# Hybrid layer: attention, top-two routed experts, latent head attention, experts again

A Trainium2 kernel in raw Bass, and a series of changes to it. Each change is traced through the code, then its result is given.

The kernel runs attention over 8 sequences of 512 tokens, then a top-two routed expert stage, then a per-token attention across heads with latent keys and values, then the expert stage again. The 32 token tiles stay in X, and routing works on 8 groups of 4 tiles, with ranks and logits in the psG bank. Each expert stage gathers its rows by DMA, multiplies on PE, scatters results to rows_out, fetches them back into YC and adds them to X in `combine`. PE, ACT, DVE, Pool and SP each run their own loop, shifted by some tiles or steps against each other. Counting semaphores such as f_done, f_ysum, b_p2 and b_wv order the hand-overs between and within the engines.

## The inputs

The reference program's inputs, by name, type and shape:

~~~text
L0_attn_a_h: float32 [8, 512, 128]
L0_attn_a_Wqvk: float32 [128, 384]
L0_attn_a_Wo: float32 [128, 128]
L0_attn_b_Wq: float32 [128, 128]
L0_attn_b_bq: float32 [128]
L0_attn_b_Wdown: float32 [128, 32]
L0_attn_b_bdown: float32 [32]
L0_attn_b_Wup: float32 [32, 256]
L0_attn_b_bup: float32 [256]
L0_attn_b_Wout: float32 [128, 128]
L0_attn_b_bout: float32 [128]
L0_ffn_gate_w: float32 [128, 24]
L0_ffn_gate_b: float32 [24]
L0_ffn_w1: float32 [24, 128, 512]
L0_ffn_b1: float32 [24, 512]
L0_ffn_w2: float32 [24, 512, 128]
L0_ffn_b2: float32 [24, 128]
~~~

## The kernel

This version passes the check below. Parts that the changes do not touch are left out, as marked.

~~~python
import math
from contextlib import ExitStack
import concourse.bass as bass
from concourse import mybir
F32 = mybir.dt.float32
BF16 = mybir.dt.bfloat16
I32 = mybir.dt.int32
ALU = mybir.AluOpType
ACT = mybir.ActivationFunctionType
AX = mybir.AxisListType
P = 128
D = 128
BATCH, SEQ = 8, 512
TILES = BATCH * SEQ // P
TPB = SEQ // P
H, HD = 16, 8
QUADS = H // 4
UNITS = BATCH * QUADS
STEPS = 10
LAG = 15
AHEAD = 6
SPLIT_AHEAD = 2
PT_SLOTS = 2 * STEPS
QS_RING, KT_RING, V_RING = 4, 4, 12
RING = 2 * TPB
EPS = 1e-5
NEG = -1e30
SLOTS = 6
HEADW = 64
HALF = 64
K48 = SLOTS * HD
LATENT = 32
NE, FF = 24, 512
FC = FF // P
GT = 4
TOKENS = TILES * P
REGION = TOKENS + P
DUMMY = NE * REGION
ROW_W = D + 2
STEP = 8
READ_AT = 4
STEP_FIRST = 4
ROW_TILES = STEP * -(-((2 * TOKENS - NE) // P + NE) // STEP)
W2_EXPERTS = 6
SEND_LAG = 3
NOWHERE = 2 * 2 * TOKENS
def hybrid_layer(nc, h, Wqvk, Wo, gate_w, gate_b, w1, w2pack, b1, b2, Wq, bq, Wdown, bdown, Wup, bup, Wout, bout, out):
    ctx = ExitStack()
    with ctx:
        def sb(name, shape, dt=F32):
            return ctx.enter_context(nc.sbuf_tensor(name, shape, dt))
        def ps(name, shape, dt=F32):
            return ctx.enter_context(nc.psum_tensor(name, shape, dt))
        def sem(name):
            return ctx.enter_context(nc.semaphore(name))
        GROUPS = TILES // GT
        X = sb("X", [P, TILES, D])
        NHALF = sb("NHALF", [P, GT])
        ONE = sb("ONE", [P, 1])
        IDF = sb("IDF", [P, P])
        IDB = sb("IDB", [P, P], BF16)
        LA = sb("LA", [P, 2, P], BF16)
        RA = sb("RA", [P, HALF], BF16)
        LB = sb("LB", [P, 2, P], BF16)
        RB = sb("RB", [P, HALF], BF16)
        WQ = sb("WQ", [D, 3 * D])
        WO = sb("WO", [D, D])
        XN = sb("XN", [P, D])
        XT = sb("XT", [D, P])
        QK = sb("QK", [P, 2, 2, QUADS, TPB, 4 * HD])
        R1 = sb("R1", [P, 2, D])
        QS = sb("QS", [P, QS_RING, 4 * TPB, HEADW], BF16)
        KS = sb("KS", [P, 2, 4 * TPB, HEADW], BF16)
        QT = sb("QT", [P, 2, 2, TPB, P], BF16)
        QT2 = sb("QT2", [P, 2, 2, TPB, P], BF16)
        KT = sb("KT", [P, KT_RING, 2, TPB, P], BF16)
        V = sb("V", [P, V_RING, H, HD + 1])
        PX = sb("PX", [P, 2, 4, 4])
        NMP = sb("NMP", [P, 2, 2, TPB, 4])
        NM, NMH = NMP[:, :, 0], NMP[:, :, 1]
        PT = sb("PT", [P, PT_SLOTS, SEQ])
        OS = sb("OS", [P, 2, SEQ])
        RS = sb("RS", [P, 4 * TPB])
        WV = sb("WV", [P, TPB, D])
        WVT = sb("WVT", [D, TPB, P])
        XG = sb("XG", [P, 2, GT, 2, ROW_W])
        XGT = sb("XGT", [D, GT, P])
# ... lines 88 to 90 left out
        XS = spent_wv[:, 0:2 * D].rearrange("p (a d) -> p a d", a=2)
        XST = spent_wv[:, 2 * D:4 * D].rearrange("p (a t) -> p a t", a=2)
        GW = sb("GW", [D, NE])
        GB = sb("GB", [P, NE])
        ONER = sb("ONER", [1, P])
        UT = sb("UT", [P, P], BF16)
        ONESB = sb("ONESB", [P, P], BF16)
        STAT = sb("STAT", [P, GT, 6])
        MEAN = sb("MEAN", [P, RING, 2])
        RSD = sb("RSD", [P, RING])
        SHIFT = sb("SHIFT", [P, RING])
        STG = sb("STG", [P, GT, 6])
        MEG = sb("MEG", [P, GT, 2])
        RSG = sb("RSG", [P, GT])
        SHG = sb("SHG", [P, GT])
        RSG1 = sb("RSG1", [P, GT])
        IOTA_E = sb("IOTA_E", [P, NE])
        IOTA_J = sb("IOTA_J", [ROW_TILES, 1])
        DEST = sb("DEST", [P, TILES, 2], I32)
        FIRST = sb("FIRST", [P, GT, NE])
        RANKS = sb("RANKS", [P, GT, NE])
        MSK = sb("MSK", [P, GT, NE], BF16)
        TOP = sb("TOP", [P, 2, GT])
        TDIF = sb("TDIF", [P, GT])
        EXPD = sb("EXPD", [P, GT])
        EXP1 = sb("EXP1", [P, GT])
        RUN0 = sb("RUN0", [P, NE])
        RUN = sb("RUN", [P, NE])
        POS = sb("POS", [P, 2, GT, 2], I32)
        CE = sb("CE", [ROW_TILES, NE])
        TI = sb("TI", [ROW_TILES, NE], I32)
        TF = sb("TF", [ROW_TILES, NE])
        TEND = sb("TEND", [ROW_TILES, NE])
        ONES_E = sb("ONES_E", [ROW_TILES, NE])
        CMP = sb("CMP", [ROW_TILES, NE])
        ERF = sb("ERF", [ROW_TILES, 2])
        EJ = sb("EJ", [1, ROW_TILES], I32)
        RJ = sb("RJ", [1, ROW_TILES], I32)
# ... lines 129 to 131 left out
        YB = sb("YB", [P, 2, D])
        XI = sb("XI", [P, STEP, ROW_W])
        XI_I, XG_I = (x.bitcast(I32) for x in (XI[:, :, :], XG[:, :, :, :, :]))
        XIT = sb("XIT", [D, 2, P])
# ... lines 136 to 138 left out
        HT = QT[:, :, :, :, :].rearrange("p a g s t -> p (a g s t)").bitcast(F32).rearrange("p (a c t) -> p a c t", a=2, c=FC)
        WARM = sb("WARM", [P, 1])
        SETTLE = sb("SETTLE", [P, 1])
        Y = sb("Y", [P, 4, D])
        YC = in_keys.rearrange("p (a k t d) -> p a k t d", a=4, k=2, t=GT)
# ... lines 144 to 155 left out
        r_pow = sem("r_pow")
        r_rstd = sem("r_rstd")
        r_more = sem("r_more")
        f_eps = sem("f_eps")
        r_eps = sem("r_eps")
        bf_pow = sem("bf_pow")
        br_pow = sem("br_pow")
# ... lines 163 to 196 left out
        rows_in = nc.dram_tensor("rows_in", [(NE + 1) * REGION, ROW_W], F32, kind="Internal").ap()
        rows_out = nc.dram_tensor("rows_out", [2 * TOKENS, D], F32, kind="Internal").ap()
        rows_out_v = rows_out.rearrange("(k t p) d -> p k t d", p=P, k=2)
        R_LINKS = 15
        E_LINKS = 10
        BQ_W = sb("BQ_W", [D, D])
        BQ_B = sb("BQ_B", [1, D])
        BD_W = sb("BD_W", [D, LATENT])
        BD_B = sb("BD_B", [LATENT, 1])
        BU_W = sb("BU_W", [LATENT + 1, 2 * D])
        BO_W = sb("BO_W", [D, D])
        BO_B = sb("BO_B", [1, D])
        LT = sb("LT", [LATENT + 1, 2, P])
        QKR = in_keys[:, 0:16 * D].rearrange("p (a b h d) -> p a b h d", a=RING, b=2, h=H)
        VB = spent_qk[:, 0:8 * D].rearrange("p (a h d) -> p a h d", a=RING, h=H)
        PROD = weights[:, 8 * FF:16 * FF].rearrange("p (a h g d) -> p a h g d", a=2, h=H, g=H)
        ATT = spent_qk[:, 12 * D:16 * D].rearrange("p (a h g) -> p a h g", a=2, h=H)
        AMX = sb("AMX", [P, 2, H])
        spent_qs = QS[:, :, :, :].rearrange("p r t c -> p (r t c)").bitcast(F32)
        PROD2 = [x.rearrange("p (g h d) -> p g h d", g=H, h=H) for x in (weights[:, 16 * FF:20 * FF], spent_qs)]
        ASUM = sb("ASUM", [P, H])
        ARS = sb("ARS", [P, 2, H])
        BWV = spent_o[:, 4 * D:6 * D].rearrange("p (a d) -> p a d", a=2)
        BWVT = spent_o[:, 6 * D:8 * D].rearrange("p (a t) -> p a t", a=2)
# ... lines 221 to 232 left out
        b_max = sem("b_max")
        b_ex = sem("b_ex")
        b_p2 = sem("b_p2")
        b_red2 = sem("b_red2")
        b_sum = sem("b_sum")
        b_rs = sem("b_rs")
        b_wv = sem("b_wv")
# ... lines 240 to 248 left out
        def choice(at, *shape):
            n = math.prod(shape)
            x = psG[:, at:at + n]
            return x if len(shape) == 1 else x.rearrange("p (a b) -> p a b", a=shape[0])
        LG, CAND = choice(0, GT, NE), choice(9 * NE, GT, NE)
        O1H = [FIRST, choice(13 * NE, GT, NE)]
        TOP2, IDX, POSF = choice(17 * NE, GT), choice(GT * NE, GT), choice(GT * NE, GT, 2)
        psXI, psH, psY = banks[0:2], banks[2:4], banks[4:6]
        psP, psF, psS = banks[0:2], banks[2], banks[4:6]
        EX = [banks[i][:, 0:H * H].rearrange("p (h g) -> p h g", h=H) for i in (3, 6)]
        x_in = [sem(f"x_in{b}") for b in range(BATCH)]
        w_in = sem("w_in")
        const_a = sem("const_a")
# ... lines 262 to 293 left out
        x1_done = sem("x1_done")
        out_sent = sem("out_sent")
        const_v = sem("const_v")
        h_v = h.rearrange("b (t p) d -> p (b t) d", p=P)
        out_v = out.rearrange("b (t p) d -> p (b t) d", p=P)
        block = ctx.enter_context(nc.Block())
        def wait(eng, semaphore, n):
            if not isinstance(n, int) or n > 0:
                eng.wait_ge(semaphore, n)
        def exists(T):
            return not isinstance(T, int) or 0 <= T < TILES
        def routed(n):
            return not isinstance(n, int) or 0 <= n < TILES // GT
        STATS_J = {5: 0, 6: 1, 7: 2, 8: 3, 10: 4, 11: 5}
        NORM_J = {13: 0, 14: 1, 17: 2, 18: 3}
        TURN_J, COPY_J, SECOND_J, LOGITS_J, EXP_J, RANKS_J = 20, 21, 22, 23, 35, 36
        TOP_J = {24: 0, 25: 1, 26: 2, 27: 3, 28: 4, 29: 5, 30: 6, 31: 7, 32: 8, 33: 9, 34: 10, 35: 11}
        ROWS_J = {37: 0, 38: 1, 40: 2, 41: 3}
        SENDS = {11: ((0, 0), (0, 1), (1, 0)), 12: ((1, 1), (2, 0)), 13: ((2, 1), (3, 0), (3, 1))}
        LN_J = {2: 0, 4: 1, 5: 2, 6: 3, 8: 4, 10: 5}
        def over_steps(slot):
            for n in range(-(AHEAD + 1) * STEPS, (UNITS + 9) * STEPS):
                slot(n, n // STEPS, n % STEPS)
        def unit(u):
            return 0 <= u < UNITS
        def ready(u):
# ... lines 320 to 324 left out
        def ffn_consts_pool(pool):
# ... lines 326 to 340 left out
            pool.iota(XI_I[:, :, D + 1], pattern=[[0, STEP]], base=NOWHERE, channel_multiplier=0).then_inc(f_const, 1)
        def empty_rows(sp, ph, c):
            places = rows_in.rearrange("(e r) w -> e r w", r=REGION)
            chunk = P * STEP
            for e in range(0, NE, 6):
                sp.dma_start(places[e:e + 6, c * chunk:(c + 1) * chunk, :].rearrange("e (p a) w -> p e (a w)", p=P),
                             XI[:, :, :].rearrange("p a w -> p (a w)").unsqueeze(1).broadcast_to([P, 6, STEP * ROW_W])
                             ).then_inc(f_empty[c], 16)
            if c == GROUPS // 2 - 1:
                sp.dma_start(places[:, TOKENS:REGION, :].rearrange("e p w -> p e w")[:, 0:NE],
                             XI[:, 0:1, :].broadcast_to([P, NE, ROW_W])).then_inc(f_empty[c], 16)
                if ph == 0:
                    sp.dma_start(rows_in[DUMMY:DUMMY + P, :], XI[:, 0, :]).then_inc(f_empty[c], 16)
        def emptied(eng, ph, c):
            last = c == GROUPS // 2 - 1
            eng.wait_ge(f_empty[c], 16 * ((4 + last) * (ph + 1) + last))
        def ffn_consts_sp(sp):
            sp.dma_start(GW[:, :], gate_w).then_inc(f_w_in, 16)
            sp.dma_start(GB[:, :], gate_b.broadcast_to([P, NE])).then_inc(f_w_in, 16)
            sp.wait_ge(f_const, 11)
            for c in range(GROUPS // 2):
                empty_rows(sp, 0, c)
        def tiles_at(x, T, count=1):
            return x[:, bass.ds(T, count), :]
        def row_at(x, T):
            return x[:, bass.ds(T, 1), :].rearrange("p a d -> p (a d)")
# ... lines 367 to 380 left out
        def deviation(pool, n, stats, rsd, shift, var_done, power_done, done):
            pool.wait_ge(var_done, n + 1)
            pool.tensor_scalar(rsd, stats[:, :, 1], EPS, None, ALU.add).then_inc(power_done, 1)
            pool.tensor_scalar(shift, stats[:, :, 0], -1.0, None, ALU.mult).then_inc(power_done, 1)
            pool.wait_ge(power_done, n * 3 + 2)
# ... lines 386 to 425 left out
        def route_normalize(act, n, par, T0, t):
            if t == 0:
                wait(act, r_scat[par], 16 * GT * (n - par))
                act.wait_ge(r_rstd, n + 1)
            a = act.activation(XG[:, par, t, 0, 0:D], row_at(X, T0 + t), ACT.Identity, scale=RSG[:, t:t + 1],
                               bias=SHG[:, t:t + 1])
            if t == GT - 1:
                a.then_inc(r_xg, 1)
# ... lines 434 to 436 left out
        def route_transpose(pe, n, par):
            pe.wait_ge(r_xg, n + 1)
            wait(pe, r_pos, n)
            for t in range(GT):
                mm = pe.transpose(psG[:, t * P:(t + 1) * P], XG[:, par, t, 0, 0:D], IDF[:, :])
            mm.then_inc(r_xT, 1)
# ... lines 443 to 445 left out
        def route_second(act, n, par):
            act.wait_ge(r_xg, n + 1)
            act.activation(XG[:, par, :, 1, 0:D], XG[:, par, :, 0, 0:D], ACT.Copy).then_inc(r_xg2, 1)
        def route_logits(pe, n):
            pe.wait_ge(r_xTc, n + 1)
            for t in range(GT):
                mm = pe.matmul(psG[:, t * NE:(t + 1) * NE], XGT[:, t, :], GW[:, :], start=True, stop=True)
            mm.then_inc(r_lg, 1)
# ... lines 454 to 464 left out
        def route_top(dve, n, i):
# ... lines 466 to 487 left out
            if i == 11:
                dve.wait_ge(r_link, R_LINKS * n + 12)
                dve.tensor_tensor(MSK[:, :, :], O1H[0][:, :, :], O1H[1][:, :, :], ALU.add).then_inc(r_mask, 1)
        def route_exp(act, n):
            act.wait_ge(r_top, n + 1)
            act.activation(EXPD[:, :], TDIF[:, :], ACT.Exp).then_inc(r_exp, 1)
        def route_ranks(pe, n):
            pe.wait_ge(r_mask, n + 1)
            ranks = psG[:, GT * NE:(2 * GT + 1) * NE].rearrange("p (t e) -> p t e", e=NE)
            pe.matmul(ranks[:, 0:GT], UT[:, :], MSK[:, :, :], start=True, stop=False, skip_group_check=True)
            for b in range(GT):
                mm = pe.matmul(ranks[:, b + 1:GT + 1], ONESB[:, :], MSK[:, b:b + 1, :].broadcast_to([P, GT - b, NE]),
                               start=False, stop=(b == GT - 1), skip_group_check=True)
            mm.then_inc(r_rank, 1)
        def route_rows(dve, n, par, i):
            wait(dve, r_link, R_LINKS * n + 12 + min(i, 3))
            if i == 0:
                dve.wait_ge(r_rank, n + 1)
                ranks = psG[:, GT * NE:2 * GT * NE].rearrange("p (t e) -> p t e", e=NE)
                dve.tensor_tensor(CAND[:, :, :], ranks, over_t(RUN[:, :]), ALU.add)
                dve.tensor_tensor(RANKS[:, :, :], ranks, over_t(RUN[:, :]), ALU.add).then_inc(r_link, 1)
                dve.wait_ge(r_exp, n + 1)
                dve.tensor_scalar(EXP1[:, :], EXPD[:, :], 1.0, None, ALU.add).then_inc(r_g1, 1)
            if i == 1:
                dve.tensor_tensor(RUN[:, :], RUN[:, :], psG[:, 2 * GT * NE:(2 * GT + 1) * NE], ALU.add)
# ... lines 513 to 515 left out
                dve.wait_ge(r_g1, n + 1)
                dve.reciprocal(XG[:, par, :, 0, D], EXP1[:, :]).then_inc(r_g2, 1)
            if i == 2:
                for k in range(2):
# ... lines 520 to 595 left out
        def fetch(eng, ph, g, k):
            buffers = len(f_yc[ph])
            before = ph * GROUPS + max(g + 1 - buffers, 0)
            if before > 0:
                eng.wait_ge(f_done, before)
            eng.dma_start(YC[:, 4 - buffers + g % buffers, k, :, :],
                          rows_out_v[:, k, g * GT:(g + 1) * GT, :]).then_inc(f_yc[ph][g % buffers], 16)
        def experts_sp(sp, ph):
# ... lines 604 to 625 left out
            def send_group(g):
                sp.wait_ge(f_done, GROUPS + g + 1)
                sp.dma_start(out_v[:, g * GT:(g + 1) * GT, :], X[:, g * GT:(g + 1) * GT, :]).then_inc(out_sent, 16)
            for i in range(STEP):
                sp.wait_ge(f_ys[i], 16 * (ROW_TILES // STEP) * (ph + 1))
            for g in range(GROUPS):
                fetch(sp, ph, g, 0)
                if ph == 0:
                    fetch(sp, ph, g, 1)
                    if 3 <= g <= GROUPS // 2 + 2:
                        sp.wait_ge(f_refill, 2)
                        empty_rows(sp, 1, g - 3)
                if ph == 1 and g >= SEND_LAG:
                    send_group(g - SEND_LAG)
            if ph == 1:
                for g in range(GROUPS - SEND_LAG, GROUPS):
                    send_group(g)
        def experts_pool(pool, ph):
            base = ph * ROW_TILES
            def body(j, u):
                pool.wait_ge(f_y, base + j + 1)
                wait(pool, e_settled, base + j)
                pool.tensor_tensor(SETTLE[:, 0:1], ONE[:, :], ONE[:, :], ALU.mult).then_inc(e_settled, 1)
                pool.indirect_dma_start(out=rows_out, out_offset=bass.IndirectOffsetOnAxis(ap=XI_I[:, u, D + 1:D + 2], axis=0),
                                        in_=Y[:, u % 4, :], in_offset=None, bounds_check=2 * TOKENS - 1,
                                        oob_is_err=False).then_inc(f_ys[u], 16)
            over_rows(body)
            if ph == 0:
# ... lines 654 to 676 left out
        def experts_pe(pe, ph):
            base = ph * ROW_TILES
            def turn(j, u):
                pe.wait_ge(f_load[u], per_buffer(ph, j, 2))
                pe.transpose(psXI[u % 2][:, 0:P], XI[:, u, 0:D], IDF[:, :]).then_inc(f_xiT, 1)
            def up(j, u):
                pe.wait_ge(f_xit, base + j + 1)
                for c in range(FC):
                    mm = pe.matmul(psH[u % 2][:, c * P:(c + 1) * P], W1[:, u, c * P:(c + 1) * P], XIT[:, u % 2, :],
                                   start=True, stop=True)
                mm.then_inc(f_up, 1)
            def down(j, u):
                e = tile_number(j)
                if j + 1 >= ROW_TILES:
                    pe.wait_ge(f_y, base + j - 1)
                pe.wait_ge(f_gelu, base + j + 1)
                for c in range(FC):
                    mm = pe.matmul(psY[u % 2][:, 0:D], HT[:, u % 2, c, :],
                                   W2[:, bass.ds(e, 1), c * D:(c + 1) * D].rearrange("p a d -> p (a d)"),
                                   start=(c == 0), stop=(c == FC - 1))
                mm.then_inc(f_down, 1)
            def body(j, u):
                if j + 1 < ROW_TILES:
                    up(j + 1, (u + 1) % STEP)
                if j + 2 < ROW_TILES:
                    turn(j + 2, (u + 2) % STEP)
                down(j, u)
            pe.wait_ge(e_flat, ph + 1)
            for i in range(2):
                mm = pe.matmul(psG[0:1, i * P:i * P + ROW_TILES], ERF[:, i:i + 1], IDF[0:ROW_TILES, 0:ROW_TILES],
                               start=True, stop=True)
            mm.then_inc(e_turned, 1)
            pe.wait_ge(e_tables, ph + 1)
            pe.wait_ge(w2_in, 16 * (NE // W2_EXPERTS + 1))
            turn(0, 0)
            turn(1, 1)
            up(0, 0)
            over_rows(body, read_ahead(pe, f"pe_expert{ph}", (EJ, NE - 1)))
        def combine(eng, ph, g, par):
# ... lines 716 to 718 left out
            y = YC[:, 4 - buffers + par]
            wait(eng, f_done, n)
            eng.wait_ge(f_yc[ph][par], (g - par) * (32 // buffers) + 32)
            eng.tensor_tensor(y[:, 0], y[:, 0], y[:, 1], ALU.add).then_inc(f_ysum, 1)
            eng.wait_ge(f_ysum, n + 1)
            eng.tensor_tensor(x, x, y[:, 0], ALU.add).then_inc(f_done, 1)
        def experts_dve(dve, ph):
            base = ph * ROW_TILES
# ... lines 727 to 729 left out
            def gated(j, u):
                e = tile_number(j)
                dve.wait_ge(f_down, base + j + 1)
                dve.tensor_tensor(YB[:, u % 2, :], psY[u % 2][:, 0:D], B2R[:, bass.ds(e * D, D)], ALU.add).then_inc(f_biased, 1)
                sent_before(dve, ph, j, 4)
                dve.wait_ge(f_biased, base + j + 1)
# ... lines 736 to 746 left out
        def over_eights(slot):
            for T in range(-3, TILES + 3 * GT):
                slot(T, T % RING, T // GT)
# ... lines 750 to 754 left out
        def attb_pool(pool):
            def products(T, s):
# ... lines 757 to 760 left out
                for a in range(0, H, heads):
                    pool.tensor_tensor(PROD[:, par, a:a + heads], q[:, a:a + heads].unsqueeze(2).broadcast_to([P, heads, H, HD]),
                                       k.unsqueeze(1).broadcast_to([P, heads, H, HD]), ALU.mult).then_inc(b_prod, 1)
            def slot(T, s, g):
                if exists(T + 1):
                    products(T + 1, (s + 1) % RING)
                if s % GT == 0 and 1 <= g + 1 < GROUPS:
                    group_power(pool, GROUPS + g + 1, (g + 1) % 2)
                if s % GT == 3 and routed(g - 1):
                    route_power(pool, GROUPS + g - 1)
                if s % GT == 0 and routed(g - 2):
                    route_numbers(pool, GROUPS + g - 2, g % 2, GT * (g - 2))
                if s % GT == 0 and 2 <= g + 2 < GROUPS:
                    combine(pool, 0, g + 2, g % 2)
                if s % GT == 1 and routed(g - 3):
                    route_settle(pool, GROUPS + g - 3)
                if s % GT > 0 and routed(g - 3):
                    rows = (((0, 0), (0, 1), (1, 0)), ((1, 1), (2, 0), (2, 1)), ((3, 0), (3, 1)))[s % GT - 1]
                    route_send(pool, GROUPS + g - 3, (g - 3) % 2, rows)
            group_power(pool, GROUPS, 0)
            over_eights(slot)
        def attb_pe(pe):
            def turn_in(T, s):
                pe.wait_ge(b_xs, T + 1)
                wait(pe, b_v, T - 1)
                pe.transpose(psP[s % 2][:, 0:P], XS[:, s % 2, :], IDF[:, :]).then_inc(b_xsT, 1)
            def queries(T, s):
                ps_ = psP[s % 2]
                pe.wait_ge(b_xst, T + 1)
                pe.matmul(ps_[:, 0:D], XST[:, s % 2, :], BQ_W[:, :], start=True, stop=False)
                pe.matmul(ps_[:, 0:D], ONER[:, :], BQ_B[:, :], start=False, stop=True)
                pe.matmul(ps_[0:LATENT, D:D + P], BD_W[:, :], XST[:, s % 2, :], start=True, stop=True).then_inc(b_ql, 1)
            def keys(T, s):
                pe.wait_ge(b_lat, T + 1)
                pe.matmul(psP[s % 2][:, 2 * D:4 * D], LT[:, s % 2, :], BU_W[:, :], start=True, stop=True).then_inc(b_kv, 1)
            def turn_out(T, s):
                pe.wait_ge(b_wv, T + 1)
                wait(pe, b_x, T)
                pe.transpose(psF[:, 0:P], BWV[:, s % 2, :], IDF[:, :]).then_inc(b_wvT, 1)
            def project_out(T, s):
                pe.wait_ge(b_wvt, T + 1)
                pe.matmul(psF[:, 0:D], BWVT[:, s % 2, :], BO_W[:, :], start=True, stop=False)
                pe.matmul(psF[:, 0:D], ONER[:, :], BO_B[:, :], start=False, stop=True).then_inc(b_o, 1)
            def total(T, s, half):
                if half == 0:
                    pe.wait_ge(b_p2, T + 1)
                    wait(pe, b_wv, T - 1)
                for v in range(half * H // 2, (half + 1) * H // 2):
                    mm = pe.matmul(psS[s % 2][:, 0:D], IDF[:, :], PROD2[s % 2][:, v, :, :], start=(v == 0), stop=(v == H - 1))
                if half == 1:
                    mm.then_inc(b_sum, 1)
            def slot(T, s, g):
                if s % GT == 0 and routed(g - 3):
                    route_ranks(pe, GROUPS + g - 3)
                if exists(T - 1):
                    total(T - 1, (s - 1) % RING, 0)
                if exists(T + 3):
                    turn_in(T + 3, (s + 3) % RING)
                if exists(T - 2):
                    turn_out(T - 2, (s - 2) % RING)
                if s % GT == 1 and routed(g - 2):
                    route_transpose(pe, GROUPS + g - 2, g % 2)
                if exists(T - 2):
                    project_out(T - 2, (s - 2) % RING)
                if exists(T + 3):
                    queries(T + 3, (s + 3) % RING)
                if exists(T - 1):
                    total(T - 1, (s - 1) % RING, 1)
                if exists(T + 3):
                    keys(T + 3, (s + 3) % RING)
                if s % GT == 1 and routed(g - 2):
                    route_logits(pe, GROUPS + g - 2)
            over_eights(slot)
        def attb_act(act):
            def turned_in(T, s):
                act.wait_ge(b_xsT, T + 1)
                act.activation(XST[:, s % 2, :], psP[s % 2][:, 0:P], ACT.Copy).then_inc(b_xst, 1)
            def latents(T, s):
                act.wait_ge(b_ql, T + 1)
                act.activation(LT[0:LATENT, s % 2, :], psP[s % 2][0:LATENT, D:D + P], ACT.Identity, bias=BD_B[:, :]).then_inc(b_lat, 1)
            def copies(T, s):
                ps_ = psP[s % 2]
                kv = ps_[:, 2 * D:4 * D].rearrange("p (h c) -> p h c", h=H)
                act.wait_ge(b_kv, T + 1)
                wait(act, b_prod, 4 * (T - 7))
                act.activation(QKR[:, s, 0], ps_[:, 0:D].rearrange("p (h c) -> p h c", h=H), ACT.Copy, scale=float(HD) ** -0.5).then_inc(b_qk, 1)
                act.activation(QKR[:, s, 1], kv[:, :, 0:HD], ACT.Copy).then_inc(b_qk, 1)
                wait(act, b_p2, T - 7)
                act.activation(VB[:, s], kv[:, :, HD:2 * HD], ACT.Copy).then_inc(b_v, 1)
            def normalize(T, s, g):
                if s % GT == 0:
                    act.wait_ge(f_rstd, GROUPS + g + 1)
                act.activation(XS[:, s % 2, :], row_at(X, T), ACT.Identity, scale=RSD[:, s:s + 1],
                               bias=SHIFT[:, s:s + 1]).then_inc(b_xs, 1)
            def exps(T, s):
                act.wait_ge(b_max, T + 1)
                wait(act, b_red2, T - 1)
                wait(act, b_p2, T - 1)
                for h in range(H):
                    a = act.activation(EX[s % 2][:, h, :], ATT[:, s % 2, h, :], ACT.Exp, bias=AMX[:, s % 2, h:h + 1])
                a.then_inc(b_ex, 1)
            def slot(T, s, g):
                if s % GT == 0 and routed(g - 3):
                    route_exp(act, GROUPS + g - 3)
                if s % GT == 2 and routed(g - 2):
                    keep_scaled(act, GROUPS + g - 2, GT * (g - 2))
                if exists(T):
                    exps(T, s)
                if exists(T + 2):
                    copies(T + 2, (s + 2) % RING)
                if exists(T + 3):
                    turned_in(T + 3, (s + 3) % RING)
                if exists(T - 2):
                    act.wait_ge(b_wvT, T - 1)
                    act.activation(BWVT[:, s % 2, :], psF[:, 0:P], ACT.Copy).then_inc(b_wvt, 1)
                if s % GT == 1 and routed(g - 2):
                    route_copy(act, GROUPS + g - 2)
                if exists(T + 3):
                    latents(T + 3, (s + 3) % RING)
                if exists(T + 4):
                    normalize(T + 4, (s + 4) % RING, g + 1)
                if s % GT == 0 and routed(g - 2):
                    for t in range(GT):
                        route_normalize(act, GROUPS + g - 2, g % 2, GT * (g - 2), t)
                if s % GT == 1 and routed(g - 2):
                    route_second(act, GROUPS + g - 2, g % 2)
            normalize(0, 0, 0)
            over_eights(slot)
        def attb_dve(dve):
            def tile_at(x, T):
                return x[:, bass.ds(T, 1), :].rearrange("p a d -> p (a d)")
            def slot(T, s, g):
                V = (s - 1) % RING
                if exists(T):
                    dve.wait_ge(b_prod, 4 * (T + 1))
                    wait(dve, b_ex, T - 1)
                    dve.tensor_reduce(ATT[:, s % 2], PROD[:, s % 2], AX.X, ALU.add).then_inc(b_att, 1)
                if exists(T):
                    dve.wait_ge(b_att, T + 1)
                    dve.tensor_reduce(AMX[:, s % 2, :], ATT[:, s % 2], AX.X, ALU.max, negate=True).then_inc(b_max, 1)
                if exists(T - 3):
                    dve.wait_ge(b_o, T - 2)
                    dve.tensor_tensor(tile_at(X, T - 3), tile_at(X, T - 3), psF[:, 0:D], ALU.add).then_inc(b_x, 1)
                if exists(T - 1):
                    dve.wait_ge(b_ex, T)
                    dve.tensor_reduce(ASUM[:, :], EX[V % 2], AX.X, ALU.add).then_inc(b_red2, 1)
                    wait(dve, b_sum, T - 2)
                    dve.tensor_tensor(PROD2[V % 2],
                                      EX[V % 2].rearrange("p h g -> p g h").unsqueeze(3).broadcast_to([P, H, H, HD]),
                                      VB[:, V].unsqueeze(2).broadcast_to([P, H, H, HD]), ALU.mult).then_inc(b_p2, 1)
                    dve.wait_ge(b_red2, T)
                    wait(dve, b_wv, T - 2)
                    dve.reciprocal(ARS[:, V % 2, :], ASUM[:, :]).then_inc(b_rs, 1)
                if exists(T - 2):
                    dve.wait_ge(b_sum, T - 1)
                    dve.wait_ge(b_rs, T - 1)
                    wait(dve, b_wvT, T - 3)
                    dve.tensor_tensor(BWV[:, s % 2, :].rearrange("p (h d) -> p h d", h=H),
                                      psS[s % 2][:, 0:D].rearrange("p (h d) -> p h d", h=H),
                                      ARS[:, s % 2, :].unsqueeze(2).broadcast_to([P, H, HD]), ALU.mult).then_inc(b_wv, 1)
                if s % GT == 0 and routed(g - 3):
                    for i in range(4):
                        route_rows(dve, GROUPS + g - 3, (g - 3) % 2, i)
                if s % GT == 1 and 1 <= g + 2 < GROUPS:
                    if g + 2 == 1:
                        combine(dve, 0, 1, 1)
                    dve.wait_ge(f_done, g + 3)
                    dve.wait_ge(b_xs, max(GT * (g + 1), 0))
                    for i in range(6):
# ... lines 930 to 992 left out
        def normalize(pool, T):
            r = T % RING
            if T % GT == 0:
                pool.wait_ge(f_rstd, T // GT + 1)
            wait(pool, xT_done, T)
            pool.tensor_scalar(XN[:, :], row_at(X, T), MEAN[:, r, 0:1], RSD[:, r:r + 1], ALU.subtract,
                               ALU.mult).then_inc(xn_done, 1)
# ... lines 1000 to 1066 left out
        def _(pe):
# ... lines 1068 to 1172 left out
            def slot(n, u, k):
                if unit(u):
                    scoresA(n, u, k)
                if 0 <= n - LAG < STEPS * UNITS:
                    scoresB(n - LAG, (n - LAG) // STEPS, (n - LAG) % STEPS)
                if unit(u - 2) and k in (0, 2, 4, 7):
                    pv(u - 2, (0, 2, 4, 7).index(k))
                if k == 1 and u % 4 == 2 and 0 <= (u - 6) // 4 < BATCH:
                    wv_transposes((u - 6) // 4)
                if k == 1 and unit(u - 1):
                    q2_transposes(u - 1)
                if k == 3 and unit(u + 1):
                    q_transposes(u + 1)
                if k == 3 and u % 4 == 2 and 0 <= (u - 6) // 4 < BATCH:
                    out_project((u - 6) // 4)
                if k == 5 and exists(u + AHEAD):
                    x_transpose(u + AHEAD)
                if k == 5 and unit(u + 1):
                    k_transposes(u + 1)
                if k == 6 and exists(u + AHEAD):
                    project(u + AHEAD)
                if k == 9 and unit(u - 2):
                    o_transposes(u - 2)
                for g, j in routes(n):
                    if j == TURN_J:
                        route_transpose(pe, g, g % 2)
                    if j == LOGITS_J:
                        route_logits(pe, g)
                    if j == RANKS_J:
                        route_ranks(pe, g)
            pe.wait_ge(f_const, 11)
            pe.wait_ge(f_w_in, 32)
            pe.wait_ge(const_ready, 26)
            pe.wait_ge(w_in, 32)
# ... lines 1207 to 1209 left out
            experts_pe(pe, 0)
            pe.wait_ge(b_w_in, 16 * 8)
            pe.wait_ge(f_y, ROW_TILES)
            attb_pe(pe)
            pe.wait_ge(b_x, TILES)
            experts_pe(pe, 1)
        @block.scalar
        def _(act):
            def xT_copy(T):
                act.wait_ge(xT_done, T + 1)
                act.activation(XT[:, :], psM[:, 0:P], ACT.Copy).then_inc(xT_copied, 1)
            def qkv_copy(T):
                b = T // TPB
                act.wait_ge(qkv_done, T + 1)
                wait(act, parts_done, 2 * QUADS * (b - 1))
                act.activation(QK[:, b % 2, :, :, T % TPB, :],
                               psM[:, :].rearrange("p (i q c) -> p i q c", i=4, q=QUADS)[:, 0:3:2], ACT.Copy).then_inc(qk_copied, 1)
                act.activation(V[:, T % V_RING, :, 0:HD], psM[:, D:2 * D].rearrange("p (h d) -> p h d", h=H),
                               ACT.Copy).then_inc(v_copied, 1)
            def qT_copy(u):
                act.wait_ge(qT_done, u + 1)
                act.activation(QT[:, u % 2], psT, ACT.Copy).then_inc(qT_copied, 1)
            def kT_copy(u):
                act.wait_ge(kT_done, u + 1)
                act.activation(KT[:, u % KT_RING], psT, ACT.Copy).then_inc(kT_copied, 1)
            def exps(m, u, k):
                if k == 0:
                    wait(act, pv_done, u - 1)
                act.wait_ge(scoresB_done, m + 1)
                act.activation(PT[:, m % PT_SLOTS, :], psB[m % 2][:, :], ACT.Exp, scale=float(D) ** -0.5).then_inc(exp_done, 1)
# ... lines 1240 to 1246 left out
            def slot(n, u, k):
                if 0 <= n - LAG < STEPS * UNITS:
                    exps(n - LAG, (n - LAG) // STEPS, (n - LAG) % STEPS)
                if k == 1 and u % 4 == 2 and 0 <= (u - 6) // 4 < BATCH:
                    wvT_copy((u - 6) // 4)
                if k == 3 and unit(u + 1):
                    qT_copy(u + 1)
                if k == 5 and exists(u + AHEAD):
                    xT_copy(u + AHEAD)
                if k == 5 and unit(u + 1):
                    kT_copy(u + 1)
                if k == 6 and exists(u + AHEAD):
                    qkv_copy(u + AHEAD)
                if k == 7 and unit(u - 2):
                    o_copy(u - 2)
                for g, j in routes(n):
                    if j in NORM_J:
                        route_normalize(act, g, g % 2, GT * g, NORM_J[j])
                    if j == COPY_J:
                        route_copy(act, g)
                    if j == SECOND_J:
                        route_second(act, g, g % 2)
                    if j == EXP_J:
                        route_exp(act, g)
# ... lines 1271 to 1276 left out
        def _(dve):
            def q2T_copy(u):
                dve.wait_ge(q2T_done, u + 1)
                dve.tensor_copy(QT2[:, u % 2], psT).then_inc(q2T_copied, 1)
            def maxes(n, u, k):
                bank, par = psA[n % 2], u % 2
                dve.wait_ge(scoresA_done, n + 1)
                if k < 4:
                    a = dve.tensor_reduce(NM[:, par, 3, k:k + 1], bank[:, :], AX.X, ALU.max, negate=True)
                elif k < 8:
                    a = dve.tensor_reduce(PX[:, par, k - 4, :], bank[:, :].rearrange("p (m t) -> p m t", m=4), AX.X, ALU.max)
                else:
                    a = dve.tensor_reduce(NM[:, par, 1, k - 8:4:2], bank[:, :].rearrange("p (m t) -> p m t", m=2), AX.X, ALU.max,
                                          negate=True)
                a.then_inc(max_done, 1)
            def m_parts(u):
                par, qs = u % 2, QS[:, u % QS_RING]
                m = NM[:, par].rearrange("p t h -> p (t h)")
                dve.wait_ge(max_done, STEPS * (u + 1))
                dve.tensor_reduce(NM[:, par, 2, :], PX[:, par, :, 0:3], AX.X, ALU.max, negate=True)
                dve.tensor_reduce(NM[:, par, 0, :], PX[:, par, :, 3:4], AX.X, ALU.max, negate=True).then_inc(nm_done, 1)
                dve.wait_ge(nm_done, u + 1)
                dve.wait_ge(qT_done, u + 1)
                dve.tensor_reduce(qs[:, :, K48], m.unsqueeze(2), AX.X, ALU.max).then_inc(m_hi_done, 1)
                dve.wait_ge(m_hi_done, 2 * u + 1)
                dve.tensor_reduce(NMH[:, par].rearrange("p t h -> p (t h)"), qs[:, :, K48:K48 + 1], AX.X, ALU.max,
                                  negate=True).then_inc(m_hi_done, 1)
                dve.wait_ge(m_hi_done, 2 * u + 2)
                with nc.allow_low_precision(reason="the rest of the maximum behind its first bf16 part"):
                    dve.tensor_reduce(qs[:, :, K48 + 1], NMP[:, par].rearrange("p i t h -> p (t h) i"), AX.X,
                                      ALU.add).then_inc(m_done, 1)
            def weigh(u):
                q = u % QUADS
                o = psM[:, :].rearrange("p (t j c) -> p t j c", t=TPB, j=4)
                rs = RS[:, :].rearrange("p (t j) -> p t j", t=TPB)
                dve.wait_ge(oT_done, u + 1)
                dve.reciprocal(rs, o[:, :, :, HD]).then_inc(rs_done, 1)
                dve.wait_ge(rs_done, u + 1)
                if q == 0:
                    wait(dve, wvT_done, u // QUADS)
                dve.tensor_tensor(WV[:, :, 32 * q:32 * q + 32].rearrange("p t (j d) -> p t j d", j=4), o[:, :, :, 0:HD],
                                  rs.unsqueeze(3).broadcast_to([P, TPB, 4, HD]), ALU.mult).then_inc(wv_done, 1)
            def add_attention(b):
                dve.wait_ge(wo_done, b + 1)
                dve.tensor_tensor(tiles_at(X, TPB * b, TPB), tiles_at(X, TPB * b, TPB),
                                  psM[:, :].rearrange("p (t c) -> p t c", t=TPB), ALU.add).then_inc(x1_done, 1)
            def slot(n, u, k):
                if k == 0 and unit(u - 3):
                    weigh(u - 3)
                if k == 2 and unit(u - 1):
                    q2T_copy(u - 1)
                if k == 4 and u % 4 == 2 and 0 <= (u - 6) // 4 < BATCH:
                    add_attention((u - 6) // 4)
                if unit(u):
                    maxes(n, u, k)
                if k == 9 and unit(u):
                    m_parts(u)
                for g in range(2, GROUPS):
                    j = n - STEPS * (4 * g - 9)
                    if j in LN_J:
                        if j == 2:
                            dve.wait_ge(x_in[g], 16)
                        if j == 5:
                            dve.wait_ge(f_rstd, g - 1)
                            dve.wait_ge(xn_done, GT * (g - 1))
                        group_stats(dve, g, GT * g, g % 2, LN_J[j])
                for g, j in routes(n):
                    if j in STATS_J:
                        if j == 5:
                            dve.wait_ge(x1_done, g + 1)
                        route_stats(dve, g, GT * g, STATS_J[j])
                    if j in TOP_J:
                        route_top(dve, g, TOP_J[j])
                    if j in ROWS_J:
                        route_rows(dve, g, g % 2, ROWS_J[j])
            dve.memset(psO[:, :], 0.0).then_inc(const_v, 1)
            dve.memset(V[:, :, :, HD], 1.0).then_inc(const_v, 1)
            dve.memset(LT[LATENT:LATENT + 1, :, :], 1.0).then_inc(b_const, 1)
            for g in range(2):
# ... lines 1356 to 1371 left out
_OUTS = [((BATCH, SEQ, D), 'float32')]
def kernel(**inputs):
# ... lines 1374 to 1399 left out
    for name, x in given.items():
        a = _np.ascontiguousarray(x)
        arrays[f"in_{name}_dram"] = a
        args.append(nc.dram_tensor(f"in_{name}_dram", a.shape, _mybir.dt.from_np(a.dtype), kind="ExternalInput").ap())
    for i, (shape, dtype) in enumerate(_OUTS):
        dt = _mybir.dt.from_np(_np.dtype(dtype))
        args.append(nc.dram_tensor(f"out_{i}_dram", shape, dt, kind="ExternalOutput").ap())
# ... lines 1407 to 1410 left out
~~~

## The check

Each version is built for the chip and then run in the instruction-level simulator with its race detector on. The run must end, and the outputs must be finite and agree with the reference within bounds. A version can fail by a data race (a PSUM bank conflict among them), a semaphore race, a deadlock, NaN or inf, wrong values, a read of memory that it has not written, or a refusal by the build. The simulator fills memory that was never written with NaN and refuses most reads of bytes that still belong to an earlier tile.

## Change 1, to the kernel above

~~~diff
--- before.py
+++ after.py
@@ -255,6 +255,7 @@
         TOP2, IDX, POSF = choice(17 * NE, GT), choice(GT * NE, GT), choice(GT * NE, GT, 2)
         psXI, psH, psY = banks[0:2], banks[2:4], banks[4:6]
         psP, psF, psS = banks[0:2], banks[2], banks[4:6]
+        psY2 = psS[1][:, :].rearrange("p (t d) -> p t d", t=GT)
         EX = [banks[i][:, 0:H * H].rearrange("p (h g) -> p h g", h=H) for i in (3, 6)]
         x_in = [sem(f"x_in{b}") for b in range(BATCH)]
         w_in = sem("w_in")
@@ -493,11 +494,12 @@
             act.activation(EXPD[:, :], TDIF[:, :], ACT.Exp).then_inc(r_exp, 1)
         def route_ranks(pe, n):
             pe.wait_ge(r_mask, n + 1)
-            ranks = psG[:, GT * NE:(2 * GT + 1) * NE].rearrange("p (t e) -> p t e", e=NE)
-            pe.matmul(ranks[:, 0:GT], UT[:, :], MSK[:, :, :], start=True, stop=False, skip_group_check=True)
-            for b in range(GT):
-                mm = pe.matmul(ranks[:, b + 1:GT + 1], ONESB[:, :], MSK[:, b:b + 1, :].broadcast_to([P, GT - b, NE]),
-                               start=False, stop=(b == GT - 1), skip_group_check=True)
+            for t in range(GT + 1):
+                out_ = psG[:, (GT + t) * NE:(GT + t + 1) * NE]
+                for b in range(t):
+                    mm = pe.matmul(out_, ONESB[:, :], MSK[:, b, :], start=(b == 0), stop=(t == GT and b == t - 1))
+                if t < GT:
+                    mm = pe.matmul(out_, UT[:, :], MSK[:, t, :], start=(t == 0), stop=True)
             mm.then_inc(r_rank, 1)
         def route_rows(dve, n, par, i):
             wait(dve, r_link, R_LINKS * n + 12 + min(i, 3))
~~~

The change rewrites route_ranks so that each column block of psG is built by its own run of matmuls over UT, ONESB and MSK, and adds an unused view psY2 of psS[1]. Two things are to be checked: whether each start=True in psG leaves the sums of finished blocks intact, and whether every block receives exactly the terms for its own tile and all earlier tiles.

The five blocks are columns `(GT + t) * NE` to `(GT + t + 1) * NE` of psG, 24 columns each, 96 to 216 together. `start=True` falls on five matmuls: the UT one of block 0, through `start=(t == 0)`, and the b = 0 one of blocks 1 to 4. The Trainium skill's PSUM page says such a matmul clears the has_written bits of the whole bank, not its data. Block t ends before block t + 1 opens, and no later matmul here names its columns, so its sums stay. Inside a block no second start falls, so its later matmuls find their bits set and add.

Block 0 takes UT with mask 0. Blocks 1 to 3 take ONESB with masks 0 to t - 1, then UT with mask t. Block 4 takes ONESB with masks 0 to 3. The removed lines gave each block the same terms. Matmuls complete in program order, so the r_rank increment on the fourteenth covers all of them before `route_rows` reads. No instruction uses psY2.

Verdict: it passes the check.

Result: the version passed the check.

## Change 2, on top of change 1

~~~diff
--- before.py
+++ after.py
@@ -156,6 +156,7 @@
         r_pow = sem("r_pow")
         r_rstd = sem("r_rstd")
         r_more = sem("r_more")
+        f_gather = sem("f_gather")
         f_eps = sem("f_eps")
         r_eps = sem("r_eps")
         bf_pow = sem("bf_pow")
@@ -214,7 +215,7 @@
         AMX = sb("AMX", [P, 2, H])
         spent_qs = QS[:, :, :, :].rearrange("p r t c -> p (r t c)").bitcast(F32)
         PROD2 = [x.rearrange("p (g h d) -> p g h d", g=H, h=H) for x in (weights[:, 16 * FF:20 * FF], spent_qs)]
-        ASUM = sb("ASUM", [P, H])
+        ASUM = sb("ASUM", [P, 2, H])
         ARS = sb("ARS", [P, 2, H])
         BWV = spent_o[:, 4 * D:6 * D].rearrange("p (a d) -> p a d", a=2)
         BWVT = spent_o[:, 6 * D:8 * D].rearrange("p (a t) -> p a t", a=2)
@@ -233,7 +234,6 @@
         b_max = sem("b_max")
         b_ex = sem("b_ex")
         b_p2 = sem("b_p2")
-        b_red2 = sem("b_red2")
         b_sum = sem("b_sum")
         b_rs = sem("b_rs")
         b_wv = sem("b_wv")
@@ -772,8 +772,6 @@
                     route_power(pool, GROUPS + g - 1)
                 if s % GT == 0 and routed(g - 2):
                     route_numbers(pool, GROUPS + g - 2, g % 2, GT * (g - 2))
-                if s % GT == 0 and 2 <= g + 2 < GROUPS:
-                    combine(pool, 0, g + 2, g % 2)
                 if s % GT == 1 and routed(g - 3):
                     route_settle(pool, GROUPS + g - 3)
                 if s % GT > 0 and routed(g - 3):
@@ -807,10 +805,19 @@
                 if half == 0:
                     pe.wait_ge(b_p2, T + 1)
                     wait(pe, b_wv, T - 1)
+                    if s % GT == 3 and T // GT + 3 < GROUPS:
+                        pe.wait_ge(f_done, T // GT + 4)
                 for v in range(half * H // 2, (half + 1) * H // 2):
                     mm = pe.matmul(psS[s % 2][:, 0:D], IDF[:, :], PROD2[s % 2][:, v, :, :], start=(v == 0), stop=(v == H - 1))
                 if half == 1:
                     mm.then_inc(b_sum, 1)
+            def gather(m, T):
+                y = YC[:, 2 + m % 2]
+                pe.wait_ge(f_yc[0][m % 2], (m - m % 2) * 16 + 32)
+                wait(pe, b_wv, T - 1)
+                for i, rows in enumerate((y[:, 0], y[:, 1], tiles_at(X, GT * m, GT))):
+                    mm = pe.matmul(psY2, IDF[:, :], rows, start=(i == 0), stop=(i == 2))
+                mm.then_inc(f_gather, 1)
             def slot(T, s, g):
                 if s % GT == 0 and routed(g - 3):
                     route_ranks(pe, GROUPS + g - 3)
@@ -832,6 +839,8 @@
                     keys(T + 3, (s + 3) % RING)
                 if s % GT == 1 and routed(g - 2):
                     route_logits(pe, GROUPS + g - 2)
+                if s % GT == 3 and 2 <= g + 3 < GROUPS:
+                    gather(g + 3, T)
             over_eights(slot)
         def attb_act(act):
             def turned_in(T, s):
@@ -856,11 +865,16 @@
                                bias=SHIFT[:, s:s + 1]).then_inc(b_xs, 1)
             def exps(T, s):
                 act.wait_ge(b_max, T + 1)
-                wait(act, b_red2, T - 1)
+                wait(act, b_rs, T - 1)
                 wait(act, b_p2, T - 1)
                 for h in range(H):
-                    a = act.activation(EX[s % 2][:, h, :], ATT[:, s % 2, h, :], ACT.Exp, bias=AMX[:, s % 2, h:h + 1])
+                    a = act.activation(EX[s % 2][:, h, :], ATT[:, s % 2, h, :], ACT.Exp, bias=AMX[:, s % 2, h:h + 1],
+                                       accum_out=ASUM[:, s % 2, h:h + 1])
                 a.then_inc(b_ex, 1)
+            def gathered(m):
+                act.wait_ge(f_gather, m - 1)
+                act.wait_ge(f_done, m)
+                act.activation(tiles_at(X, GT * m, GT), psY2, ACT.Copy).then_inc(f_done, 1)
             def slot(T, s, g):
                 if s % GT == 0 and routed(g - 3):
                     route_exp(act, GROUPS + g - 3)
@@ -886,6 +900,8 @@
                         route_normalize(act, GROUPS + g - 2, g % 2, GT * (g - 2), t)
                 if s % GT == 1 and routed(g - 2):
                     route_second(act, GROUPS + g - 2, g % 2)
+                if s % GT == 3 and 2 <= g + 3 < GROUPS:
+                    gathered(g + 3)
             normalize(0, 0, 0)
             over_eights(slot)
         def attb_dve(dve):
@@ -905,14 +921,12 @@
                     dve.tensor_tensor(tile_at(X, T - 3), tile_at(X, T - 3), psF[:, 0:D], ALU.add).then_inc(b_x, 1)
                 if exists(T - 1):
                     dve.wait_ge(b_ex, T)
-                    dve.tensor_reduce(ASUM[:, :], EX[V % 2], AX.X, ALU.add).then_inc(b_red2, 1)
                     wait(dve, b_sum, T - 2)
                     dve.tensor_tensor(PROD2[V % 2],
                                       EX[V % 2].rearrange("p h g -> p g h").unsqueeze(3).broadcast_to([P, H, H, HD]),
                                       VB[:, V].unsqueeze(2).broadcast_to([P, H, H, HD]), ALU.mult).then_inc(b_p2, 1)
-                    dve.wait_ge(b_red2, T)
                     wait(dve, b_wv, T - 2)
-                    dve.reciprocal(ARS[:, V % 2, :], ASUM[:, :]).then_inc(b_rs, 1)
+                    dve.reciprocal(ARS[:, V % 2, :], ASUM[:, V % 2, :]).then_inc(b_rs, 1)
                 if exists(T - 2):
                     dve.wait_ge(b_sum, T - 1)
                     dve.wait_ge(b_rs, T - 1)
@@ -1323,16 +1337,16 @@
                 dve.tensor_tensor(tiles_at(X, TPB * b, TPB), tiles_at(X, TPB * b, TPB),
                                   psM[:, :].rearrange("p (t c) -> p t c", t=TPB), ALU.add).then_inc(x1_done, 1)
             def slot(n, u, k):
-                if k == 0 and unit(u - 3):
-                    weigh(u - 3)
+                if unit(u):
+                    maxes(n, u, k)
+                if k == 9 and unit(u):
+                    m_parts(u)
                 if k == 2 and unit(u - 1):
                     q2T_copy(u - 1)
                 if k == 4 and u % 4 == 2 and 0 <= (u - 6) // 4 < BATCH:
                     add_attention((u - 6) // 4)
-                if unit(u):
-                    maxes(n, u, k)
-                if k == 9 and unit(u):
-                    m_parts(u)
+                if k == 0 and unit(u - 3):
+                    weigh(u - 3)
                 for g in range(2, GROUPS):
                     j = n - STEPS * (4 * g - 9)
                     if j in LN_J:
~~~

The change moves the later first-phase combines from Pool to a PE gather and an ACT copy, takes ASUM from the Exp accumulator, and reorders DVE attention work. Two things are to be checked: whether total writes psS[1] only after gathered has read psY2, and whether f_ysum still reaches each count for which combine waits in both phases.

`gather` fills psY2, all of psS[1], at the end of PE slots T = -1, 3, ..., 19 for m = 2 to 7, and `gathered(m)` reads it and raises f_done to m + 1. For m = 3 to 7 the next writer is `total(T)` with that same T, which waits for f_done at `T // GT + 4`, equal to m + 1. For m = 2 it is total(1), waiting for b_p2 at 2. That needs b_ex from `exps(1)`, behind `gathered(2)` on ACT's in-order queue. This place holds.

f_ysum rises only in `combine`, once per call. The Pool call is gone and `gathered` raises only f_done, so groups 0 and 1 leave f_ysum at 2 while f_done reaches 8. The wait is for n + 1, with n counting groups over both phases, as `GROUPS + g + 1` in `send_group` does. Second-phase group 0 has n = 8: its own sum makes f_ysum 3, and it waits for 9. Groups 1 to 7 first need f_done at 9 or more, which only the addition behind this wait provides. `send_group(0)` waits for that 9 too, and the circle is closed.

Verdict: it deadlocks.

Result: the version deadlocked.

~~~text
DeadlockException: Deadlock detected!
simulate(): machine quiescent with 6 timeline(s) still parked — deadlock:
  Core 0: DVE waits for an instruction of its own.
  Core 0: DVE is stuck at I-32520 (TensorTensor, kernel.py:726): f_ysum (Sem175) is 3 and must be >= 9. DVE I-32523 (TensorTensor, kernel.py:724) would add 1, but comes 2 instructions after this wait, on the same engine; 6 more instructions would add to it.
  Core 0: PE is stuck at I-32564 (EventSemaphore, just after kernel.py:696): barrier_Pool_Activation_PE_DVE_SP_release (Sem97) is 0 and must be >= 1. PL I-32571 (EventSemaphore) would add 4, but comes 1 instruction after I-32570, where PL is stuck.
[cut]
~~~

## Change 3, on top of change 1

~~~diff
--- before.py
+++ after.py
@@ -156,6 +156,7 @@
         r_pow = sem("r_pow")
         r_rstd = sem("r_rstd")
         r_more = sem("r_more")
+        f_gather = sem("f_gather")
         f_eps = sem("f_eps")
         r_eps = sem("r_eps")
         bf_pow = sem("bf_pow")
@@ -214,7 +215,7 @@
         AMX = sb("AMX", [P, 2, H])
         spent_qs = QS[:, :, :, :].rearrange("p r t c -> p (r t c)").bitcast(F32)
         PROD2 = [x.rearrange("p (g h d) -> p g h d", g=H, h=H) for x in (weights[:, 16 * FF:20 * FF], spent_qs)]
-        ASUM = sb("ASUM", [P, H])
+        ASUM = sb("ASUM", [P, 2, H])
         ARS = sb("ARS", [P, 2, H])
         BWV = spent_o[:, 4 * D:6 * D].rearrange("p (a d) -> p a d", a=2)
         BWVT = spent_o[:, 6 * D:8 * D].rearrange("p (a t) -> p a t", a=2)
@@ -233,7 +234,6 @@
         b_max = sem("b_max")
         b_ex = sem("b_ex")
         b_p2 = sem("b_p2")
-        b_red2 = sem("b_red2")
         b_sum = sem("b_sum")
         b_rs = sem("b_rs")
         b_wv = sem("b_wv")
@@ -634,9 +634,9 @@
                 fetch(sp, ph, g, 0)
                 if ph == 0:
                     fetch(sp, ph, g, 1)
-                    if 3 <= g <= GROUPS // 2 + 2:
+                    if 1 <= g <= GROUPS // 2:
                         sp.wait_ge(f_refill, 2)
-                        empty_rows(sp, 1, g - 3)
+                        empty_rows(sp, 1, g - 1)
                 if ph == 1 and g >= SEND_LAG:
                     send_group(g - SEND_LAG)
             if ph == 1:
@@ -722,7 +722,7 @@
             wait(eng, f_done, n)
             eng.wait_ge(f_yc[ph][par], (g - par) * (32 // buffers) + 32)
             eng.tensor_tensor(y[:, 0], y[:, 0], y[:, 1], ALU.add).then_inc(f_ysum, 1)
-            eng.wait_ge(f_ysum, n + 1)
+            eng.wait_ge(f_ysum, 2 * ph + g + 1)
             eng.tensor_tensor(x, x, y[:, 0], ALU.add).then_inc(f_done, 1)
         def experts_dve(dve, ph):
             base = ph * ROW_TILES
@@ -811,6 +811,13 @@
                     mm = pe.matmul(psS[s % 2][:, 0:D], IDF[:, :], PROD2[s % 2][:, v, :, :], start=(v == 0), stop=(v == H - 1))
                 if half == 1:
                     mm.then_inc(b_sum, 1)
+            def gather(m, T):
+                y = YC[:, 2 + m % 2]
+                pe.wait_ge(f_yc[0][m % 2], (m - m % 2) * 16 + 32)
+                wait(pe, b_wv, T - 1)
+                for i, rows in enumerate((y[:, 0], y[:, 1], tiles_at(X, GT * m, GT))):
+                    mm = pe.matmul(psY2, IDF[:, :], rows, start=(i == 0), stop=(i == 2))
+                mm.then_inc(f_gather, 1)
             def slot(T, s, g):
                 if s % GT == 0 and routed(g - 3):
                     route_ranks(pe, GROUPS + g - 3)
@@ -832,6 +839,8 @@
                     keys(T + 3, (s + 3) % RING)
                 if s % GT == 1 and routed(g - 2):
                     route_logits(pe, GROUPS + g - 2)
+                if s % GT == 3 and 2 <= g + 3 < GROUPS:
+                    gather(g + 3, T)
             over_eights(slot)
         def attb_act(act):
             def turned_in(T, s):
@@ -856,11 +865,16 @@
                                bias=SHIFT[:, s:s + 1]).then_inc(b_xs, 1)
             def exps(T, s):
                 act.wait_ge(b_max, T + 1)
-                wait(act, b_red2, T - 1)
+                wait(act, b_rs, T - 1)
                 wait(act, b_p2, T - 1)
                 for h in range(H):
-                    a = act.activation(EX[s % 2][:, h, :], ATT[:, s % 2, h, :], ACT.Exp, bias=AMX[:, s % 2, h:h + 1])
+                    a = act.activation(EX[s % 2][:, h, :], ATT[:, s % 2, h, :], ACT.Exp, bias=AMX[:, s % 2, h:h + 1],
+                                       accum_out=ASUM[:, s % 2, h:h + 1])
                 a.then_inc(b_ex, 1)
+            def gathered(m):
+                act.wait_ge(f_gather, m - 1)
+                act.wait_ge(f_done, m)
+                act.activation(tiles_at(X, GT * m, GT), psY2, ACT.Copy).then_inc(f_done, 1)
             def slot(T, s, g):
                 if s % GT == 0 and routed(g - 3):
                     route_exp(act, GROUPS + g - 3)
@@ -886,6 +900,8 @@
                         route_normalize(act, GROUPS + g - 2, g % 2, GT * (g - 2), t)
                 if s % GT == 1 and routed(g - 2):
                     route_second(act, GROUPS + g - 2, g % 2)
+                if s % GT == 3 and 2 <= g + 3 < GROUPS:
+                    gathered(g + 3)
             normalize(0, 0, 0)
             over_eights(slot)
         def attb_dve(dve):
@@ -905,14 +921,12 @@
                     dve.tensor_tensor(tile_at(X, T - 3), tile_at(X, T - 3), psF[:, 0:D], ALU.add).then_inc(b_x, 1)
                 if exists(T - 1):
                     dve.wait_ge(b_ex, T)
-                    dve.tensor_reduce(ASUM[:, :], EX[V % 2], AX.X, ALU.add).then_inc(b_red2, 1)
                     wait(dve, b_sum, T - 2)
                     dve.tensor_tensor(PROD2[V % 2],
                                       EX[V % 2].rearrange("p h g -> p g h").unsqueeze(3).broadcast_to([P, H, H, HD]),
                                       VB[:, V].unsqueeze(2).broadcast_to([P, H, H, HD]), ALU.mult).then_inc(b_p2, 1)
-                    dve.wait_ge(b_red2, T)
                     wait(dve, b_wv, T - 2)
-                    dve.reciprocal(ARS[:, V % 2, :], ASUM[:, :]).then_inc(b_rs, 1)
+                    dve.reciprocal(ARS[:, V % 2, :], ASUM[:, V % 2, :]).then_inc(b_rs, 1)
                 if exists(T - 2):
                     dve.wait_ge(b_sum, T - 1)
                     dve.wait_ge(b_rs, T - 1)
@@ -1323,16 +1337,16 @@
                 dve.tensor_tensor(tiles_at(X, TPB * b, TPB), tiles_at(X, TPB * b, TPB),
                                   psM[:, :].rearrange("p (t c) -> p t c", t=TPB), ALU.add).then_inc(x1_done, 1)
             def slot(n, u, k):
-                if k == 0 and unit(u - 3):
-                    weigh(u - 3)
+                if unit(u):
+                    maxes(n, u, k)
+                if k == 9 and unit(u):
+                    m_parts(u)
                 if k == 2 and unit(u - 1):
                     q2T_copy(u - 1)
                 if k == 4 and u % 4 == 2 and 0 <= (u - 6) // 4 < BATCH:
                     add_attention((u - 6) // 4)
-                if unit(u):
-                    maxes(n, u, k)
-                if k == 9 and unit(u):
-                    m_parts(u)
+                if k == 0 and unit(u - 3):
+                    weigh(u - 3)
                 for g in range(2, GROUPS):
                     j = n - STEPS * (4 * g - 9)
                     if j in LN_J:
~~~

The change adds gather and gathered for the later first-phase groups, accumulates ASUM during Exp, renumbers the f_ysum wait, issues empty_rows earlier, and reorders DVE attention work. Two things are to be checked: whether the f_ysum count in combine matches the increments made across both phases, and whether total writes psS[1] only after gathered has read psY2 from that bank.

The call `combine(pool, 0, g + 2, g % 2)` remains, so first-phase groups 0 to 7 raise f_ysum to 8. Second-phase group 0 waits for 2 + 0 + 1 = 3, already met before its own sum is written. That is a fault, but one of the second phase.

After `gather(3, 3)` the next writer of psS[1] is `total(3)`, which waits for b_p2 at 4 and b_wv at 2. The first follows `exps(3)`, which stands before `gathered(3)` on ACT, and neither needs `gathered(3)`, so psY2 can be overwritten unread. This fault begins at tile 3.

An earlier one lies in YC. In PE slot -1 `gather(2, -1)` reads `y[:, 0]` and `y[:, 1]` of `YC[:, 2]` once f_yc[0][0] is 64. In Pool slot 0 `combine` for group 2 waits for f_done at 2 and the same 64, then writes its sum into that `y[:, 0]`. The gather posts only f_gather, and only `gathered` waits for it. Nothing orders Pool's write after PE's read, so the two race on YC; a late read would also count `y[:, 1]` twice.

Verdict: it fails with a data race.

Result: the version failed with a data race.

~~~text
RaceCondition: Single-core race (core 0)
WRITE(PT) without proper synchronization with prior op READ(PT) which is PE instruction #4954, but this WRITE is only synchronized with PE instructions through #4948.
Prior Instruction I-14408 :  PE Matmult wait:S[f_yc00]>=64 out=[dt.float32@bank5_set:[[512, 128], [1, 512]]] in=[dt.float32@PT_set+2048:[[10240, 128], [1, 512]], dt.float32@IDF_set:[[128, 128], [1, 128]]] start_tensor_calc=True stop_tensor_calc=False tile_size=(128, 128) tile_position=(0, 0) 
Current Instruction I-4423 :  PL TensorTensor wait:S[f_yc00]>=64 out=[dt.float32@PT_set+2048:[[10240, 128], [1, 512]]] in=[dt.float32@PT_set+2048:[[10240, 128], [1, 512]], dt.float32@PT_set+2560:[[10240, 128], [1, 512]]] op=AluOpType.add  update:S[f_ysum]++1
~~~
